# A change to a kernel

A Trainium2 kernel in Tile for eight cores. Each change is traced through the code before it is run; then its result is given, and at the end why.

## The inputs

From the reference program:

~~~python
kernel_name = 'mk_adj_resnorm_d1_adj_512_d124f0'
_drawn_inputs = setup_float32
def setup_float32(seed: int = 0):
    np.random.seed(seed)
    _w = jnp.asarray
    def _rec_inputs():
        import jax
        import jax.numpy as jnp
        _gk = jax.random.key(0)
        x = -0.0005963 + 1.001 * jax.random.normal(jax.random.fold_in(_gk, 1), (3327, 512), jnp.float32)
        _w = (1.0 + jnp.arange(3327, dtype=jnp.float32)) ** -0.5
        _w = _w / _w.mean()
        _pij = jnp.clip(0.00480914 * _w[:, None] * _w[None, :], 0.0, 1.0)
        _a = jax.random.uniform(jax.random.fold_in(_gk, 2), (3327, 3327)) < _pij
        _af = _a.astype(jnp.float32)
        adj = _af
        return x, adj
    x, adj = _rec_inputs()
    def _L0_gnn_setup():
        import jax, jax.numpy as jnp
        import numpy as np
        N = 6144
        D_IN = 512
        D_OUT = 512
        DENSITY = 0.005
        key = jax.random.key(0)
        ks = jax.random.split(key, 12)
        x = jax.random.normal(ks[0], (N, D_IN), dtype=jnp.float32)
        adj_a = (jax.random.uniform(ks[1], (N, N)) < DENSITY).astype(jnp.float32)
        adj_b = (jax.random.uniform(ks[2], (N, N)) < DENSITY).astype(jnp.float32)
        W_sa = jax.random.normal(ks[3], (D_IN, D_OUT), dtype=jnp.float32) * (1.414 / np.sqrt(D_IN + D_OUT))
        a_sa = jax.random.normal(ks[4], (1, 2 * D_OUT), dtype=jnp.float32) * (1.414 / np.sqrt(1 + 2 * D_OUT))
        stdv = 1.0 / np.sqrt(D_OUT)
        W_gcnb = jax.random.uniform(ks[5], (D_IN, D_OUT), minval=-stdv, maxval=stdv, dtype=jnp.float32)
        b_gcnb = jax.random.uniform(ks[6], (D_OUT,), minval=-stdv, maxval=stdv, dtype=jnp.float32)
        s = 1.0 / np.sqrt(2 * D_IN)
        Wa = jax.random.uniform(ks[7], (1, 2 * D_IN), minval=-s, maxval=s, dtype=jnp.float32)
        ba = jax.random.uniform(ks[8], (1,), minval=-s, maxval=s, dtype=jnp.float32)
        Wb = jax.random.uniform(ks[9], (1, 2 * D_IN), minval=-s, maxval=s, dtype=jnp.float32)
        bb = jax.random.uniform(ks[10], (1,), minval=-s, maxval=s, dtype=jnp.float32)
        return {'x': x, 'adj_a': adj_a, 'adj_b': adj_b, 'W_sa': W_sa, 'a_sa': a_sa, 'W_gcnb': W_gcnb, 'b_gcnb': b_gcnb, 'Wa': Wa, 'ba': ba, 'Wb': Wb, 'bb': bb}
    _L0_gnn_all = _L0_gnn_setup()
    _L0_gnn_in = {k: v for k, v in _L0_gnn_all.items() if k in ('W_sa', 'a_sa', 'W_gcnb', 'b_gcnb', 'Wa', 'ba', 'Wb', 'bb', )}
    del _L0_gnn_all
    return {
        "x": x,
        "adj": adj,
        "L0_gnn_W_sa": _L0_gnn_in["W_sa"],
        "L0_gnn_a_sa": _L0_gnn_in["a_sa"],
        "L0_gnn_W_gcnb": _L0_gnn_in["W_gcnb"],
        "L0_gnn_b_gcnb": _L0_gnn_in["b_gcnb"],
        "L0_gnn_Wa": _L0_gnn_in["Wa"],
        "L0_gnn_ba": _L0_gnn_in["ba"],
        "L0_gnn_Wb": _L0_gnn_in["Wb"],
        "L0_gnn_bb": _L0_gnn_in["bb"],
    }
def setup_float32(seed=0):
    import zlib
    import numpy as np
    out = dict(_drawn_inputs(seed))
    spreads = {}
    factors = {'L0_gnn_a_sa': 3.283, 'L0_gnn_b_gcnb': 21.63, 'L0_gnn_Wa': 3.196}
    for name, (base, spread) in spreads.items():
        noise = np.random.default_rng([zlib.crc32(name.encode()), seed]).standard_normal(out[name].shape)
        drawn = base * np.exp(spread * noise) if base else spread * noise
        out[name] = jnp.asarray(drawn.astype(out[name].dtype))
    for name, factor in factors.items():
        out[name] = (out[name] * factor).astype(out[name].dtype)
    return out
def setup_inputs():
    return {k: jnp.asarray(v).astype(jnp.bfloat16) for k, v in setup_float32(0).items()}
~~~

## The kernel

This version passes the check below.

~~~python
from contextlib import ExitStack
from concourse import bass, mybir
from concourse.expressions import smax, smin
N = 3327
D = 512
NB = 26
RI = 416
JG = 832
TILES = [(0, 128), (128, 128), (256, 96), (352, 64)]
XCH = [(0, 4), (4, 8), (8, 14), (14, 20), (20, 26)]
ACH = [(0, 8), (8, 16), (16, 26)]
F32 = mybir.dt.float32
BF = mybir.dt.bfloat16
I16 = mybir.dt.int16
AF = mybir.ActivationFunctionType
OP = mybir.AluOpType
ET = mybir.EngineType
def input_shard_spec():
    return {}
def kernel(tc, ins, outs):
    with ExitStack() as es:
        body(tc, ins, outs, es)
def body(tc, ins, outs, es):
    nc = tc.nc
    x, adj = ins["x"], ins["adj"]
    wsa, asa = ins["L0_gnn_W_sa"], ins["L0_gnn_a_sa"]
    wg, bg = ins["L0_gnn_W_gcnb"], ins["L0_gnn_b_gcnb"]
    Wa, ba, Wb, bb = ins["L0_gnn_Wa"], ins["L0_gnn_ba"], ins["L0_gnn_Wb"], ins["L0_gnn_bb"]
    out = outs[0]
    def jbase(a):
        return JG * a - (1 if a >= 1 else 0)
    big = es.enter_context(tc.sbuf_pool(name="big", bufs=1))
    wk = es.enter_context(tc.sbuf_pool(name="wk", bufs=2))
    sm = es.enter_context(tc.sbuf_pool(name="sm", bufs=1))
    ps_misc = es.enter_context(tc.psum_pool(name="ps_misc", bufs=2))
    ps_st = es.enter_context(tc.psum_pool(name="ps_st", bufs=2))
    ps_acc = es.enter_context(tc.psum_pool(name="ps_acc", bufs=1))
    es.enter_context(tc.manual_schedule(engines={ET.PE, ET.DVE, ET.Activation, ET.Pool, ET.SP}))
    xs = big.tile([128, NB, D], BF, name="xs")
    adjn = big.tile([128, 13, JG], BF, name="adjn")
    at = big.tile([128, NB, RI], BF, name="at")
    ex = big.tile([128, NB, RI], BF, name="ex")
    ws = big.tile([128, 4, D], BF, name="ws")
    wgs = big.tile([128, 4, D], BF, name="wgs")
    bg_b = sm.tile([128, D], BF, name="bg_b")
    wrow = sm.tile([24, 128], BF, name="wrow")
    gbias = sm.tile([128, 2], BF, name="gbias")
    ident_f = sm.tile([128, 128], F32, name="ident_f")
    ident = sm.tile([128, 128], BF, name="ident")
    ones_f = sm.tile([128, 1], F32, name="ones_f")
    acc = sm.tile([128, 2, RI], F32, name="acc")
    mhalf = sm.tile([128, 1], F32, name="mhalf")
    nc.gpsimd.memset(ident_f[:], 1.0)
    nc.gpsimd.affine_select(out=ident_f[:], in_=ident_f[:], compare_op=OP.is_equal, fill=0.0,
                            base=0, pattern=[[-1, 128]], channel_multiplier=1)
    nc.vector.tensor_copy(ident[:], ident_f[:])
    nc.gpsimd.memset(ones_f[:], 1.0)
    nc.gpsimd.memset(mhalf[:], -0.5)
    nc.scalar.dma_start(out=ws[:], in_=wsa[:, :].rearrange("(t p) o -> p t o", p=128))
    nc.scalar.dma_start(out=wrow[0:8, :], in_=asa[0, :].rearrange("(t p) -> t p", p=128))
    nc.scalar.dma_start(out=wrow[8:16, :], in_=Wa[0, :].rearrange("(t p) -> t p", p=128))
    nc.scalar.dma_start(out=wrow[16:24, :], in_=Wb[0, :].rearrange("(t p) -> t p", p=128))
    nc.scalar.preload_act_table(AF.Exp)
    def load_x(eng, c):
        b0, b1 = XCH[c]
        for a in range(4):
            r0 = jbase(a) + 32 * b0
            eng.dma_start(
                out=xs[32 * a:32 * a + 32, b0:b1, :],
                in_=x[r0:r0 + 32 * (b1 - b0), :].rearrange("(b c) d -> c b d", c=32))
    def load_adj(eng, c):
        b0, b1 = ACH[c]
        for a in range(4):
            c0 = jbase(a) + 32 * b0
            eng.dma_start(
                out=adjn[32 * a:32 * a + 32, :, 32 * b0:32 * b1],
                in_=adj[bass.ds(st, RI), c0:c0 + 32 * (b1 - b0)].rearrange("(g r) c -> r g c", r=32))
    pid = nc.sync.partition_id()
    st = nc.sync.snap(smax(smin(pid * RI - smin(pid >> 1, 1), 7 * RI - 1), 0), min_val=0, max_val=7 * RI - 1)
    xo = []
    for t, (i0, n) in enumerate(TILES):
        xt = sm.tile([128, D], BF, name=f"xo{t}")
        nc.sync.dma_start(out=xt[:n, :], in_=x[bass.ds(st + i0, n), :])
        xo.append(xt)
    load_adj(nc.sync, 0)
    load_x(nc.sync, 0)
    load_x(nc.sync, 1)
    load_adj(nc.sync, 1)
    load_x(nc.sync, 2)
    load_adj(nc.sync, 2)
    load_x(nc.sync, 3)
    load_x(nc.sync, 4)
    nc.sync.dma_start(out=wgs[:], in_=wg[:, :].rearrange("(t p) o -> p t o", p=128))
    nc.sync.dma_start(out=gbias[:, 0:1], in_=ba[None, :].partition_broadcast(128))
    nc.sync.dma_start(out=gbias[:, 1:2], in_=bb[None, :].partition_broadcast(128))
    nc.sync.dma_start(out=bg_b[:], in_=bg[None, :].partition_broadcast(128))
    aw = sm.tile([128, 24], BF, name="aw")
    wtt = sm.tile([128, 4, D], BF, name="wtt")
    pw = ps_misc.tile([128, 1024], BF, name="pm")
    nc.tensor.transpose(pw[:, :24], wrow[:, :], ident[:24, :24])
    nc.scalar.copy(aw[:], pw[:, :24])
    for q in range(2):
        pq = ps_st.tile([128, 2, D], BF, name="pst")
        for k in range(2):
            for dt in range(4):
                ot = 2 * q + k
                nc.tensor.transpose(pq[:, k, 128 * dt:128 * dt + 128], ws[:, dt, 128 * ot:128 * ot + 128], ident[:, :])
        if q == 0:
            nc.scalar.copy(wtt[:, 0:2, :], pq[:])
        else:
            nc.vector.tensor_copy(wtt[:, 2:4, :], pq[:])
    pv = ps_misc.tile([128, 4, 2], F32, name="pm")
    for dt in range(4):
        for ot in range(4):
            nc.tensor.matmul(pv[:, dt, :], wtt[:, ot, 128 * dt:128 * dt + 128], aw[:, ot:ot + 5:4],
                             start=(ot == 0), stop=(ot == 3))
    vf = sm.tile([128, 4, 2], F32, name="vf")
    vhl = sm.tile([128, 4, 2, 2], BF, name="vhl")
    nc.vector.tensor_copy(vf[:], pv[:])
    nc.vector.tensor_copy(vhl[:, :, :, 0], vf[:])
    nc.vector.tensor_tensor(vhl[:, :, :, 1], vf[:], vhl[:, :, :, 0], OP.subtract)
    psA = [ps_acc.tile([128, D], F32, name=f"psA{dt}") for dt in range(4)]
    def mm_a(b, dt):
        nc.tensor.matmul(psA[dt][:, :RI], xs[:, b, 128 * dt:128 * dt + 128], at[:, b, :],
                         start=(b == 0), stop=(b == NB - 1))
    def transpose_adj(b):
        nc.vector.transpose(
            at[:, b:b + 2, :].rearrange("p b (g r) -> p g b r", r=32),
            adjn[:, :, 32 * b:32 * b + 64].rearrange("p g (b r) -> p g b r", r=32))
    xT = sm.tile([128, 4, RI], BF, name="xT")
    for h in range(2):
        pt = ps_st.tile([128, 2, D], BF, name="pst")
        for k in range(2):
            dt = 2 * h + k
            for t, (i0, n) in enumerate(TILES):
                nc.tensor.transpose(pt[:, k, i0:i0 + n], xo[t][:n, 128 * dt:128 * dt + 128], ident[:n, :n])
        nc.scalar.copy(xT[:, 2 * h:2 * h + 2, :], pt[:, :, :RI])
    psr = ps_misc.tile([32, 13, 2], F32, name="pm")
    for q in range(13):
        for dt in range(4):
            nc.tensor.matmul(psr[:, q, :], xT[:, dt, 32 * q:32 * q + 32], vhl[:, dt, 1, :],
                             start=(dt == 0), stop=(dt == 3))
    srm = sm.tile([32, 13], F32, name="srm")
    srh = sm.tile([32, 13], F32, name="srh")
    nc.vector.tensor_copy(srh[:], psr[:, :, 0])
    nc.vector.tensor_tensor(srm[:], srh[:], psr[:, :, 1], OP.add)
    srg = sm.tile([32, 8, 13], F32, name="srg")
    with tc.collective(replica_groups=[list(range(8))], shared_outs=[srg[:]], sems=1) as cc:
        (recv,) = cc.sems
        inc = cc.remote_dma_broadcast_einops(srg[:], srm[:], remote_sem=recv, repeat="R p f -> S p R f")
        cc.wait_inc(recv, inc, acquire=[srg[:]])
    nc.vector.memset(adjn[32:64, :, 0:1], 0.0)
    for b in range(0, 8, 2):
        transpose_adj(b)
    for b in range(0, 2):
        for dt in range(4):
            mm_a(b, dt)
    psl = ps_misc.tile([128, D], F32, name="pm")
    for k in range(8):
        nc.tensor.matmul(psl[:, :RI], vhl[:, k // 2, 0, k % 2:k % 2 + 1].to_broadcast([128, 128]), xT[:, k // 2, :],
                         start=(k == 0), stop=(k == 7))
    slb = sm.tile([128, RI], F32, name="slb")
    nc.scalar.mul(slb[:], psl[:, :RI], 0.99)
    sr = sm.tile([128, NB], F32, name="sr")
    sr01 = sm.tile([128, NB], F32, name="sr01")
    sr99 = sm.tile([128, NB], F32, name="sr99")
    srm01 = sm.tile([128, NB], F32, name="srm01")
    for a in range(4):
        nc.scalar.copy(sr[32 * a:32 * a + 32, :].rearrange("p (h f) -> p h f", h=2), srg[:, 2 * a:2 * a + 2, :])
    nc.vector.tensor_scalar(sr01[:], sr[:], 0.01, None, OP.mult)
    nc.vector.tensor_scalar(sr99[:], sr[:], 0.99, None, OP.mult)
    nc.vector.tensor_scalar(srm01[:], sr[:], -0.01, None, OP.mult)
    y2 = sm.tile([128, 4, RI], BF, name="y2")
    def make_e(b0):
        tmp = wk.tile([128, 2, RI], F32, name="tmp")
        mk = wk.tile([128, 2, RI], I16, name="mk")
        b = b0 + 1
        nc.vector.tensor_scalar(tmp[:, 0, :], slb[:], sr[:, b0:b0 + 1], sr01[:, b0:b0 + 1], OP.add, OP.max)
        nc.scalar.activation(tmp[:, 1, :], slb[:], AF.Relu, bias=sr99[:, b:b + 1], scale=1.0)
        nc.scalar.activation(ex[:, b, :], tmp[:, 1, :], AF.Exp, bias=srm01[:, b:b + 1], scale=-1.0)
        nc.scalar.activation(ex[:, b0, :], tmp[:, 0, :], AF.Exp, scale=-1.0)
        nc.vector.tensor_scalar(mk[:], at[:, b0:b0 + 2, :], 0.0, -1.0, OP.not_equal, OP.mult)
        return mk
    def mask_e(b0, mk):
        e16 = ex[:, b0:b0 + 2, :].bitcast(I16)
        nc.vector.tensor_tensor(e16, e16, mk[:], OP.bitwise_and)
        if b0 == 0:
            nc.gpsimd.tensor_copy(acc[:], ex[:, b0:b0 + 2, :])
        else:
            nc.gpsimd.tensor_tensor(acc[:], acc[:], ex[:, b0:b0 + 2, :], OP.add)
    for b in range(2, 8):
        for dt in range(4):
            mm_a(b, dt)
    prev = None
    for k in range(13):
        mk = make_e(2 * k)
        if k < 9:
            transpose_adj(8 + 2 * k)
            if k < 7:
                for b in (8 + 2 * k, 9 + 2 * k):
                    for dt in range(4):
                        mm_a(b, dt)
            if k == 8:
                for dt in range(4):
                    for b in range(NB - 4, NB):
                        mm_a(b, dt)
        if prev is not None:
            mask_e(*prev)
        prev = (2 * k, mk)
        if k == 10:
            for dt in range(4):
                nc.scalar.copy(y2[:, dt, :], psA[dt][:, :RI])
    mask_e(*prev)
    half = sm.tile([128, 2], F32, name="half")
    nc.vector.tensor_scalar(half[:], gbias[:], 0.5, None, OP.mult)
    gates, bts, eps = [], [], []
    def stage_b(t):
        i0, n = TILES[t]
        pb = ps_st.tile([128, D], F32, name="pst")
        for dt in range(4):
            nc.tensor.matmul(pb[:n, :], y2[:, dt, i0:i0 + n], wgs[:, dt, :], start=(dt == 0), stop=(dt == 3))
        pg = ps_misc.tile([128, D], F32, name="pm")
        for dt in range(4):
            nc.tensor.matmul(pg[:n, 2:3], xT[:, dt, i0:i0 + n], vhl[:, dt, 0, 0:1], start=(dt == 0), stop=(dt == 3))
        for dt in range(4):
            nc.tensor.matmul(pg[:n, 0:2], xT[:, dt, i0:i0 + n], aw[:, 12 + dt:21 + dt:8], start=(dt == 0), stop=False)
        for dt in range(4):
            nc.tensor.matmul(pg[:n, 0:2], y2[:, dt, i0:i0 + n], aw[:, 8 + dt:17 + dt:8], start=False, stop=(dt == 3))
        g = sm.tile([128, 2], F32, name=f"g{t}")
        for q in range(2):
            nc.scalar.activation(g[:n, q:q + 1], pg[:n, q:q + 1], AF.Tanh, bias=half[:n, q:q + 1], scale=0.5)
        nc.vector.tensor_scalar(g[:n, :], g[:n, :], 0.5, 0.5, OP.mult, OP.add)
        ep = sm.tile([128, 1], F32, name=f"ep{t}")
        nc.scalar.activation(ep[:n, :], pg[:n, 2:3], AF.Exp, scale=0.01)
        bt = sm.tile([128, D], F32, name=f"bt{t}")
        nc.scalar.activation(bt[:n, :], pb[:n, :], AF.Copy, scale=g[:n, 1:2])
        nc.vector.scalar_tensor_tensor(bt[:n, :], bg_b[:n, :], g[:n, 1:2], bt[:n, :], OP.mult, OP.add)
        eps.append(ep)
        gates.append(g)
        bts.append(bt)
    everys = [sm.tile([n, 8, D], BF, name=f"every{t}") for t, (i0, n) in enumerate(TILES)]
    cc = es.enter_context(tc.collective(replica_groups=[list(range(8))], shared_outs=[e[:] for e in everys], sems=4))
    def stage_a(t, pe):
        i0, n = TILES[t]
        y1 = wk.tile([128, 4, 128], BF, name="y1")
        nc.vector.tensor_copy(y1[:, 0:2, :n], pe[:, 0:2, :])
        nc.scalar.copy(y1[:, 2:4, :n], pe[:, 2:4, :])
        pd = ps_misc.tile([128, D], F32, name="pm")
        for k in range(2):
            nc.tensor.matmul(pd[:n, 0:1], acc[:, k, i0:i0 + n], ones_f[:, 0:1], start=(k == 0), stop=(k == 1))
        sa = sm.tile([128, 1], F32, name=f"sa{t}")
        nc.vector.tensor_scalar(sa[:n, :], eps[t][:n, :], 1e-5, pd[:n, 0:1], OP.mult, OP.add)
        nc.vector.reciprocal(sa[:n, :], sa[:n, :])
        nc.vector.tensor_tensor(sa[:n, :], sa[:n, :], gates[t][:n, 0:1], OP.mult)
        pz = ps_st.tile([128, D], F32, name="pst")
        for dt in range(4):
            nc.tensor.matmul(pz[:n, :], y1[:, dt, :n], ws[:, dt, :], start=(dt == 0), stop=(dt == 3))
        z = wk.tile([128, D], F32, name="z")
        nc.vector.scalar_tensor_tensor(z[:n, :], pz[:n, :], sa[:n, :], bts[t][:n, :], OP.mult, OP.add)
        nc.scalar.activation(z[:n, :], z[:n, :], AF.Tanh, scale=0.5)
        y = wk.tile([128, D], F32, name="y")
        nc.vector.scalar_tensor_tensor(y[:n, :], z[:n, :], 0.5, xo[t][:n, :], OP.mult, OP.add)
        stt = sm.tile([128, 6], F32, name=f"st{t}")
        nc.vector.bn_stats(stt[:n, :], y[:n, :])
        mv = sm.tile([128, 2], F32, name=f"mv{t}")
        nc.vector.bn_aggr(mv[:n, :], stt[:n, :])
        rs = sm.tile([128, 1], F32, name=f"rs{t}")
        nc.vector.tensor_scalar(rs[:n, :], mv[:n, 1:2], 1e-5, None, OP.add)
        nc.gpsimd.tensor_tensor(rs[:n, :], rs[:n, :], mhalf[:n, :], OP.pow)
        res = sm.tile([n, D], BF, name=f"res{t}")
        nc.vector.tensor_scalar(res[:, :], y[:n, :], mv[:n, 0:1], rs[:n, :], OP.subtract, OP.mult)
        every = everys[t]
        inc = cc.remote_dma_broadcast_einops(every[:], res[:], remote_sem=cc.sems[t], repeat="R p f -> S p R f")
        cc.wait_inc(cc.sems[t], inc, acquire=[every[:]])
        nc.sync.dma_start(out=out[i0:i0 + n, :], in_=every[:, 0, :])
        nc.sync.dma_start(out=out[RI:2 * RI, :][i0:i0 + n, :], in_=every[:, 1, :])
        nc.sync.dma_start(out=out[2 * RI - 1:N, :].rearrange("(r q) d -> q r d", r=6)[i0:i0 + n],
                          in_=every[:, 2:8, :])
    for t in range(4):
        stage_b(t)
    pend = None
    for t, (i0, n) in enumerate(TILES):
        pe = ps_acc.tile([128, 4, n], F32, name=f"psA{t}")
        for b in range(NB):
            for dt in range(4):
                nc.tensor.matmul(pe[:, dt, :], xs[:, b, 128 * dt:128 * dt + 128], ex[:, b, i0:i0 + n],
                                 start=(b == 0 and dt == 0), stop=(b == NB - 1), skip_group_check=True)
            if t > 0 and b == 7:
                stage_a(*pend)
        pend = (t, pe)
    stage_a(*pend)
~~~

## The check

Each version is built for the chip and then run in the instruction-level simulator with its race detector on. The run must end, and the outputs must be finite and agree with the reference within bounds. A version can fail by a data race, a semaphore race, a deadlock, NaN or inf, wrong values, a read of memory that it has not written, or a refusal by the build. The simulator fills memory that was never written with NaN and refuses most reads of bytes that still belong to an earlier tile. Tile gives a tile its slot at its first write; tiles of one tag take their slots in the order in which the code first writes them, while other ready work may be reordered; a deadlock over slots is found when the kernel is built.

## Change 1, to the kernel above

~~~diff
--- before.py
+++ after.py
@@ -32,7 +32,7 @@
     big = es.enter_context(tc.sbuf_pool(name="big", bufs=1))
     wk = es.enter_context(tc.sbuf_pool(name="wk", bufs=2))
     sm = es.enter_context(tc.sbuf_pool(name="sm", bufs=1))
-    ps_misc = es.enter_context(tc.psum_pool(name="ps_misc", bufs=2))
+    ps_misc = es.enter_context(tc.psum_pool(name="ps_misc", bufs=1))
     ps_st = es.enter_context(tc.psum_pool(name="ps_st", bufs=2))
     ps_acc = es.enter_context(tc.psum_pool(name="ps_acc", bufs=1))
     es.enter_context(tc.manual_schedule(engines={ET.PE, ET.DVE, ET.Activation, ET.Pool, ET.SP}))
@@ -43,23 +43,22 @@
     ws = big.tile([128, 4, D], BF, name="ws")
     wgs = big.tile([128, 4, D], BF, name="wgs")
     bg_b = sm.tile([128, D], BF, name="bg_b")
-    wrow = sm.tile([24, 128], BF, name="wrow")
+    arow = sm.tile([8, 128], BF, name="arow")
+    wrow = sm.tile([16, 128], BF, name="wrow")
     gbias = sm.tile([128, 2], BF, name="gbias")
     ident_f = sm.tile([128, 128], F32, name="ident_f")
     ident = sm.tile([128, 128], BF, name="ident")
     ones_f = sm.tile([128, 1], F32, name="ones_f")
     acc = sm.tile([128, 2, RI], F32, name="acc")
-    mhalf = sm.tile([128, 1], F32, name="mhalf")
     nc.gpsimd.memset(ident_f[:], 1.0)
     nc.gpsimd.affine_select(out=ident_f[:], in_=ident_f[:], compare_op=OP.is_equal, fill=0.0,
                             base=0, pattern=[[-1, 128]], channel_multiplier=1)
     nc.vector.tensor_copy(ident[:], ident_f[:])
+    mhalf = sm.tile([128, 1], F32, name="mhalf")
     nc.gpsimd.memset(ones_f[:], 1.0)
     nc.gpsimd.memset(mhalf[:], -0.5)
     nc.scalar.dma_start(out=ws[:], in_=wsa[:, :].rearrange("(t p) o -> p t o", p=128))
-    nc.scalar.dma_start(out=wrow[0:8, :], in_=asa[0, :].rearrange("(t p) -> t p", p=128))
-    nc.scalar.dma_start(out=wrow[8:16, :], in_=Wa[0, :].rearrange("(t p) -> t p", p=128))
-    nc.scalar.dma_start(out=wrow[16:24, :], in_=Wb[0, :].rearrange("(t p) -> t p", p=128))
+    nc.scalar.dma_start(out=arow[:, :], in_=asa[0, :].rearrange("(t p) -> t p", p=128))
     nc.scalar.preload_act_table(AF.Exp)
     def load_x(eng, c):
         b0, b1 = XCH[c]
@@ -91,14 +90,21 @@
     load_x(nc.sync, 3)
     load_x(nc.sync, 4)
     nc.sync.dma_start(out=wgs[:], in_=wg[:, :].rearrange("(t p) o -> p t o", p=128))
+    nc.sync.dma_start(out=wrow[0:8, :], in_=Wa[0, :].rearrange("(t p) -> t p", p=128))
+    nc.sync.dma_start(out=wrow[8:16, :], in_=Wb[0, :].rearrange("(t p) -> t p", p=128))
     nc.sync.dma_start(out=gbias[:, 0:1], in_=ba[None, :].partition_broadcast(128))
     nc.sync.dma_start(out=gbias[:, 1:2], in_=bb[None, :].partition_broadcast(128))
     nc.sync.dma_start(out=bg_b[:], in_=bg[None, :].partition_broadcast(128))
-    aw = sm.tile([128, 24], BF, name="aw")
+    pwm = ps_misc.tile([128, 128], F32, name="pm")
+    for _ in range(36):
+        nc.tensor.matmul(pwm[:, :], ident[:, :], ident[:, :], start=True, stop=True)
+    av = sm.tile([128, 8], BF, name="av")
+    aw = sm.tile([128, 16], BF, name="aw")
     wtt = sm.tile([128, 4, D], BF, name="wtt")
+    xT = sm.tile([128, 4, RI], BF, name="xT")
     pw = ps_misc.tile([128, 1024], BF, name="pm")
-    nc.tensor.transpose(pw[:, :24], wrow[:, :], ident[:24, :24])
-    nc.scalar.copy(aw[:], pw[:, :24])
+    nc.tensor.transpose(pw[:, :8], arow[:, :], ident[:8, :8])
+    nc.scalar.copy(av[:], pw[:, :8])
     for q in range(2):
         pq = ps_st.tile([128, 2, D], BF, name="pst")
         for k in range(2):
@@ -109,10 +115,20 @@
             nc.scalar.copy(wtt[:, 0:2, :], pq[:])
         else:
             nc.vector.tensor_copy(wtt[:, 2:4, :], pq[:])
+    for h in range(2):
+        pt = ps_acc.tile([128, 2, D], BF, name=f"psA{h}")
+        for k in range(2):
+            dt = 2 * h + k
+            for t, (i0, n) in enumerate(TILES):
+                nc.tensor.transpose(pt[:, k, i0:i0 + n], xo[t][:n, 128 * dt:128 * dt + 128], ident[:n, :n])
+        if h == 0:
+            nc.scalar.copy(xT[:, 0:2, :], pt[:, :, :RI])
+        else:
+            nc.vector.tensor_copy(xT[:, 2:4, :], pt[:, :, :RI])
     pv = ps_misc.tile([128, 4, 2], F32, name="pm")
     for dt in range(4):
         for ot in range(4):
-            nc.tensor.matmul(pv[:, dt, :], wtt[:, ot, 128 * dt:128 * dt + 128], aw[:, ot:ot + 5:4],
+            nc.tensor.matmul(pv[:, dt, :], wtt[:, ot, 128 * dt:128 * dt + 128], av[:, ot:ot + 5:4],
                              start=(ot == 0), stop=(ot == 3))
     vf = sm.tile([128, 4, 2], F32, name="vf")
     vhl = sm.tile([128, 4, 2, 2], BF, name="vhl")
@@ -123,18 +139,13 @@
     def mm_a(b, dt):
         nc.tensor.matmul(psA[dt][:, :RI], xs[:, b, 128 * dt:128 * dt + 128], at[:, b, :],
                          start=(b == 0), stop=(b == NB - 1))
+    def mm_a4(b):
+        for dt in range(4):
+            mm_a(b, dt)
     def transpose_adj(b):
         nc.vector.transpose(
             at[:, b:b + 2, :].rearrange("p b (g r) -> p g b r", r=32),
             adjn[:, :, 32 * b:32 * b + 64].rearrange("p g (b r) -> p g b r", r=32))
-    xT = sm.tile([128, 4, RI], BF, name="xT")
-    for h in range(2):
-        pt = ps_st.tile([128, 2, D], BF, name="pst")
-        for k in range(2):
-            dt = 2 * h + k
-            for t, (i0, n) in enumerate(TILES):
-                nc.tensor.transpose(pt[:, k, i0:i0 + n], xo[t][:n, 128 * dt:128 * dt + 128], ident[:n, :n])
-        nc.scalar.copy(xT[:, 2 * h:2 * h + 2, :], pt[:, :, :RI])
     psr = ps_misc.tile([32, 13, 2], F32, name="pm")
     for q in range(13):
         for dt in range(4):
@@ -142,6 +153,8 @@
                              start=(dt == 0), stop=(dt == 3))
     srm = sm.tile([32, 13], F32, name="srm")
     srh = sm.tile([32, 13], F32, name="srh")
+    nc.vector.memset(adjn[32:64, :, 0:1], 0.0)
+    transpose_adj(0)
     nc.vector.tensor_copy(srh[:], psr[:, :, 0])
     nc.vector.tensor_tensor(srm[:], srh[:], psr[:, :, 1], OP.add)
     srg = sm.tile([32, 8, 13], F32, name="srg")
@@ -149,36 +162,38 @@
         (recv,) = cc.sems
         inc = cc.remote_dma_broadcast_einops(srg[:], srm[:], remote_sem=recv, repeat="R p f -> S p R f")
         cc.wait_inc(recv, inc, acquire=[srg[:]])
-    nc.vector.memset(adjn[32:64, :, 0:1], 0.0)
-    for b in range(0, 8, 2):
+    for b in range(2, 12, 2):
         transpose_adj(b)
-    for b in range(0, 2):
-        for dt in range(4):
-            mm_a(b, dt)
+    mm_a4(0)
+    mm_a4(1)
     psl = ps_misc.tile([128, D], F32, name="pm")
     for k in range(8):
         nc.tensor.matmul(psl[:, :RI], vhl[:, k // 2, 0, k % 2:k % 2 + 1].to_broadcast([128, 128]), xT[:, k // 2, :],
                          start=(k == 0), stop=(k == 7))
     slb = sm.tile([128, RI], F32, name="slb")
     nc.scalar.mul(slb[:], psl[:, :RI], 0.99)
+    for b in range(2, 12):
+        mm_a4(b)
     sr = sm.tile([128, NB], F32, name="sr")
     sr01 = sm.tile([128, NB], F32, name="sr01")
     sr99 = sm.tile([128, NB], F32, name="sr99")
     srm01 = sm.tile([128, NB], F32, name="srm01")
     for a in range(4):
         nc.scalar.copy(sr[32 * a:32 * a + 32, :].rearrange("p (h f) -> p h f", h=2), srg[:, 2 * a:2 * a + 2, :])
+    nc.vector.tensor_scalar(sr99[:], sr[:], 0.99, None, OP.mult)
     nc.vector.tensor_scalar(sr01[:], sr[:], 0.01, None, OP.mult)
-    nc.vector.tensor_scalar(sr99[:], sr[:], 0.99, None, OP.mult)
     nc.vector.tensor_scalar(srm01[:], sr[:], -0.01, None, OP.mult)
     y2 = sm.tile([128, 4, RI], BF, name="y2")
+    half = sm.tile([128, 2], F32, name="half")
+    gates, bts, eps = [], [], []
     def make_e(b0):
         tmp = wk.tile([128, 2, RI], F32, name="tmp")
         mk = wk.tile([128, 2, RI], I16, name="mk")
         b = b0 + 1
         nc.vector.tensor_scalar(tmp[:, 0, :], slb[:], sr[:, b0:b0 + 1], sr01[:, b0:b0 + 1], OP.add, OP.max)
         nc.scalar.activation(tmp[:, 1, :], slb[:], AF.Relu, bias=sr99[:, b:b + 1], scale=1.0)
+        nc.scalar.activation(ex[:, b0, :], tmp[:, 0, :], AF.Exp, scale=-1.0)
         nc.scalar.activation(ex[:, b, :], tmp[:, 1, :], AF.Exp, bias=srm01[:, b:b + 1], scale=-1.0)
-        nc.scalar.activation(ex[:, b0, :], tmp[:, 0, :], AF.Exp, scale=-1.0)
         nc.vector.tensor_scalar(mk[:], at[:, b0:b0 + 2, :], 0.0, -1.0, OP.not_equal, OP.mult)
         return mk
     def mask_e(b0, mk):
@@ -188,44 +203,26 @@
             nc.gpsimd.tensor_copy(acc[:], ex[:, b0:b0 + 2, :])
         else:
             nc.gpsimd.tensor_tensor(acc[:], acc[:], ex[:, b0:b0 + 2, :], OP.add)
-    for b in range(2, 8):
-        for dt in range(4):
-            mm_a(b, dt)
-    prev = None
-    for k in range(13):
-        mk = make_e(2 * k)
-        if k < 9:
-            transpose_adj(8 + 2 * k)
-            if k < 7:
-                for b in (8 + 2 * k, 9 + 2 * k):
-                    for dt in range(4):
-                        mm_a(b, dt)
-            if k == 8:
-                for dt in range(4):
-                    for b in range(NB - 4, NB):
-                        mm_a(b, dt)
-        if prev is not None:
-            mask_e(*prev)
-        prev = (2 * k, mk)
-        if k == 10:
-            for dt in range(4):
-                nc.scalar.copy(y2[:, dt, :], psA[dt][:, :RI])
-    mask_e(*prev)
-    half = sm.tile([128, 2], F32, name="half")
-    nc.vector.tensor_scalar(half[:], gbias[:], 0.5, None, OP.mult)
-    gates, bts, eps = [], [], []
-    def stage_b(t):
+    def mm_e(pe, b, i0, n):
+        for dt in range(4):
+            nc.tensor.matmul(pe[:, dt, :], xs[:, b, 128 * dt:128 * dt + 128], ex[:, b, i0:i0 + n],
+                             start=(b == 0 and dt == 0), stop=(b == NB - 1), skip_group_check=True)
+    pes = [ps_acc.tile([128, 4, TILES[0][1]], F32, name="psE")]
+    def stage_b_pe(t, pgall):
         i0, n = TILES[t]
         pb = ps_st.tile([128, D], F32, name="pst")
         for dt in range(4):
             nc.tensor.matmul(pb[:n, :], y2[:, dt, i0:i0 + n], wgs[:, dt, :], start=(dt == 0), stop=(dt == 3))
-        pg = ps_misc.tile([128, D], F32, name="pm")
+        pg = pgall[:, t, :]
         for dt in range(4):
             nc.tensor.matmul(pg[:n, 2:3], xT[:, dt, i0:i0 + n], vhl[:, dt, 0, 0:1], start=(dt == 0), stop=(dt == 3))
         for dt in range(4):
-            nc.tensor.matmul(pg[:n, 0:2], xT[:, dt, i0:i0 + n], aw[:, 12 + dt:21 + dt:8], start=(dt == 0), stop=False)
-        for dt in range(4):
-            nc.tensor.matmul(pg[:n, 0:2], y2[:, dt, i0:i0 + n], aw[:, 8 + dt:17 + dt:8], start=False, stop=(dt == 3))
+            nc.tensor.matmul(pg[:n, 0:2], xT[:, dt, i0:i0 + n], aw[:, 4 + dt:13 + dt:8], start=(dt == 0), stop=False)
+        for dt in range(4):
+            nc.tensor.matmul(pg[:n, 0:2], y2[:, dt, i0:i0 + n], aw[:, dt:9 + dt:8], start=False, stop=(dt == 3))
+        return pb, pg
+    def stage_b_post(t, pb, pg):
+        i0, n = TILES[t]
         g = sm.tile([128, 2], F32, name=f"g{t}")
         for q in range(2):
             nc.scalar.activation(g[:n, q:q + 1], pg[:n, q:q + 1], AF.Tanh, bias=half[:n, q:q + 1], scale=0.5)
@@ -238,6 +235,45 @@
         eps.append(ep)
         gates.append(g)
         bts.append(bt)
+    prev = None
+    sb = {}
+    for k in range(13):
+        mk = make_e(2 * k)
+        if k < 7:
+            transpose_adj(12 + 2 * k)
+            if k < 5:
+                mm_a4(12 + 2 * k)
+                mm_a4(13 + 2 * k)
+            if k == 6:
+                for dt in range(4):
+                    for b in range(NB - 4, NB):
+                        mm_a(b, dt)
+                paw = ps_misc.tile([128, 16], BF, name="pm")
+                nc.tensor.transpose(paw[:, :], wrow[:, :], ident[:16, :16])
+        if k == 8:
+            nc.scalar.copy(aw[:], paw[:])
+            nc.scalar.copy(y2[:, 0, :], psA[0][:, :RI])
+            nc.vector.tensor_copy(y2[:, 1, :], psA[1][:, :RI])
+        if k == 9:
+            nc.scalar.copy(y2[:, 2, :], psA[2][:, :RI])
+            nc.vector.tensor_copy(y2[:, 3, :], psA[3][:, :RI])
+            nc.vector.tensor_scalar(half[:], gbias[:], 0.5, None, OP.mult)
+        if prev is not None:
+            mask_e(*prev)
+        prev = (2 * k, mk)
+        if k >= 2:
+            for b in (2 * k - 4, 2 * k - 3):
+                mm_e(pes[0], b, *TILES[0])
+        if k == 9:
+            pgall = ps_acc.tile([128, 4, 4], F32, name="psA0")
+            sb[0] = stage_b_pe(0, pgall)
+        if k == 11:
+            sb[1] = stage_b_pe(1, pgall)
+    mask_e(*prev)
+    stage_b_post(0, *sb[0])
+    stage_b_post(1, *sb[1])
+    for b in range(22, 26):
+        mm_e(pes[0], b, *TILES[0])
     everys = [sm.tile([n, 8, D], BF, name=f"every{t}") for t, (i0, n) in enumerate(TILES)]
     cc = es.enter_context(tc.collective(replica_groups=[list(range(8))], shared_outs=[e[:] for e in everys], sems=4))
     def stage_a(t, pe):
@@ -265,8 +301,7 @@
         mv = sm.tile([128, 2], F32, name=f"mv{t}")
         nc.vector.bn_aggr(mv[:n, :], stt[:n, :])
         rs = sm.tile([128, 1], F32, name=f"rs{t}")
-        nc.vector.tensor_scalar(rs[:n, :], mv[:n, 1:2], 1e-5, None, OP.add)
-        nc.gpsimd.tensor_tensor(rs[:n, :], rs[:n, :], mhalf[:n, :], OP.pow)
+        nc.gpsimd.scalar_tensor_tensor(rs[:n, :], mv[:n, 1:2], 1e-5, mhalf[:n, :], OP.add, OP.pow)
         res = sm.tile([n, D], BF, name=f"res{t}")
         nc.vector.tensor_scalar(res[:, :], y[:n, :], mv[:n, 0:1], rs[:n, :], OP.subtract, OP.mult)
         every = everys[t]
@@ -276,16 +311,18 @@
         nc.sync.dma_start(out=out[RI:2 * RI, :][i0:i0 + n, :], in_=every[:, 1, :])
         nc.sync.dma_start(out=out[2 * RI - 1:N, :].rearrange("(r q) d -> q r d", r=6)[i0:i0 + n],
                           in_=every[:, 2:8, :])
-    for t in range(4):
-        stage_b(t)
-    pend = None
+    pe = pes[0]
     for t, (i0, n) in enumerate(TILES):
+        if t == 0:
+            continue
+        prev_pe = pe
         pe = ps_acc.tile([128, 4, n], F32, name=f"psA{t}")
         for b in range(NB):
-            for dt in range(4):
-                nc.tensor.matmul(pe[:, dt, :], xs[:, b, 128 * dt:128 * dt + 128], ex[:, b, i0:i0 + n],
-                                 start=(b == 0 and dt == 0), stop=(b == NB - 1), skip_group_check=True)
-            if t > 0 and b == 7:
-                stage_a(*pend)
-        pend = (t, pe)
-    stage_a(*pend)
+            mm_e(pe, b, i0, n)
+            if t == 1 and b in (2, 6):
+                u = 2 if b == 2 else 3
+                sb[u] = stage_b_pe(u, pgall)
+                stage_b_post(u, *sb[u])
+            if b == (9 if t == 1 else 5):
+                stage_a(t - 1, prev_pe)
+    stage_a(3, pe)
~~~

### Trace

1. The hunks, in the diff's order.
 - `ps_misc` goes from 2 buffers to 1.
 - `wrow` splits into `arow` [8,128] and `wrow` [16,128]; the `Wa` and `Wb` loads move to the sync queue; `mhalf` is declared later.
 - 36 matmuls are added into `pwm` (tag pm). `aw` becomes `av` [128,8] plus a later `aw` [128,16].
 - The `xT` transposes move earlier, into tags psA0 and psA1. The second copy goes to VectorE.
 - The memset of `adjn` and `transpose_adj(0)` move ahead of the `srh` copy. Blocks 2..11 are transposed next, and blocks 2..11 of `mm_a` run before the main loop.
 - The main loop is re-indexed, and the tile-0 accumulation is folded into it under the new tag psE.
 - `stage_b` splits in two; `pg` becomes a slice of one `pgall` (tag psA0).
 - `rs` becomes one `gpsimd.scalar_tensor_tensor`.
 - The tail loop skips t=0 and runs `stage_b` 2 and 3 inside t=1.

2. PSUM space. Before: pm 2, pst 2, psA0..3 4, so 8 banks. After: pm 1, pst 2, psA0..3 plus psE 5, so 8 again. `pt` [128,2,512] bf16 is 2048 bytes, `pes[0]` [128,4,128] fp32 is 2048, `pw` [128,1024] bf16 is 2048. Each fits one bank, and eight banks exist.

3. Does one pm slot deadlock? First writes in order: `pwm`, `pw`, `pv`, `psr`, `psl`, `paw`, then four `pd`.
 - `pwm` has only TensorE writers, so `pw` follows once they finish.
 - `pw` is freed by `nc.scalar.copy(av[:], pw[:, :8])`, which waits for nothing later on PE.
 - `pv` is freed by the `vf` copy. VectorE reaches it after the `wtt[:, 2:4]` and `xT[:, 2:4]` copies, whose PE transposes are issued before `pv`.
 - `psr` is freed by `srh` and `srm`. VectorE runs the memset and `transpose_adj(0)` first; these wait on the `adjn` loads alone.
 - `psl` is freed by the `slb` multiply, `paw` by the `aw` copy at k=8, and each `pd` by its `sa` operation.
 No freeing instruction sits behind a PE instruction that needs the slot.

4. Tag psA. psA0 carries `pt` h=0, `psA[0]`, then `pgall`. `pt` is freed by the ScalarE `xT` copy before `mm_a(0,0)`. `psA[0]` is freed by `nc.scalar.copy(y2[:, 0, :], psA[0][:, :RI])` at k=8, and `pgall` is first written at k=9. psA1 carries `pt` h=1, `psA[1]`, then `pe` of t=1; the `y2[:, 1, :]` copy frees it at k=8. psA2 and psA3 are freed at k=9. All three are freed well before the tail loop.

5. Tag pst: `pq` twice, `pb0` (k=9), `pb1` (k=11), `pb2`, `pb3`, `pz0`.. `pb2` needs `pb0` freed; `stage_b_post(0, ...)` precedes the tail. `pb3` needs `pb1`, freed by post 1. `pz0` at t=1, b=9 needs `pb2`, whose post runs at b=2. No cycle appears.

6. Weight columns. `av[:, ot:ot+5:4]` gives ot and ot+4, for ot=3 columns 3 and 7 of 8. In the new `aw`, Wa is 0..7 and Wb is 8..15. `aw[:, 4 + dt:13 + dt:8]` at dt=3 is 7:16:8, so 7 and 15; the old 15 and 23 minus 8. `aw[:, dt:9 + dt:8]` at dt=0 gives 0 and 8. Same values. `wrow` is written by two sync DMAs before its transpose in program order.

7. The adjacency blocks. Before the loop blocks 0..11 are transposed. In the loop `transpose_adj(12 + 2 * k)` for k=0..6 gives 12..24. `mm_a4` covers 0, 1, 2..11, then 12..21 for k=0..4, and 22..25 at k=6, after the transposes at k=5 and k=6. All 26 occur once, start at 0, stop at 25. The memset of column 0 on partitions 32..63 still follows the chunk-0 load and precedes `transpose_adj(0)`, so the duplicated column 831 stays zero.

8. Is `ex` read before masking? At k, `mm_e` reads pair k-2; `mask_e(*prev)` masks pair k-1 at that same trip. At k=2 blocks 0 and 1 were masked at k=1. At k=12 blocks 20 and 21 were masked at k=11. Blocks 22..25 come after the last `mask_e`. Every read follows its mask, and Tile orders the engines. The make_e swap of two Exp calls writes disjoint rows.

9. `pes[0]`: only b=0, dt=0 has `start`. The Trainium skill on PSUM says a first_mm clears the bits of the bank over the written quadrants, and that later matmuls overwrite where bits are clear. M is 128, so dt 1..3 overwrite at b=0 and add afterwards. Intervening starts hit other banks.

10. Four tiles now share `pgall`'s bank. Could t=1's `start` at k=11 damage t=0, not yet read? t=0's groups are closed by `stop` at k=9; PSUM clears bits, not data, by the same page. The columns are disjoint: 4t..4t+2. Within one t, the column-2 group closes before the 0:2 group opens, and 0:2 stays open across eight consecutive matmuls with no other start. Could ScalarE read t=0 or t=2 while PE writes another t? That is one bank, a collision hazard, but both accesses are to one tile, and Tile orders any same-bank pair of two engines within a tensor. Post 0 and 1 depend on writes issued earlier, so no cycle.

11. Stage inputs. `half` is written at k=9, ahead of post 0. `eps`, `gates`, `bts` are appended in order 0, 1, 2, 3; post 3 runs at t=1, b=6. `stage_a(0, pes[0])` at b=9, `stage_a(1)` at t=2, b=5, `stage_a(2)` at t=3, then `stage_a(3, pe)`. Each receives the matching accumulator with 26 blocks done.

12. The new Pool operation: (var + 1e-5) pow -0.5, with `mv`, `mhalf` and `rs` all in SBUF, so the ban on GpSimd in PSUM is not touched. The arithmetic equals the pair removed. Pow on Pool already runs in the old line; whether the combined form is accepted there, the Trainium skill does not say. `mhalf` is filled by the earlier Pool memset.

13. Weighing up. No fault was found in slots, coverage, columns or first reads. The riskiest new access is the shared `pgall` bank; closed groups and same-tile bank ordering close it. The Pool `scalar_tensor_tensor` leaves a small chance of a refusal. The forecast is a pass.

Verdict before the run: it passes the check (chance of passing: 83 in 100).

### Result

The version was refused by the build.

~~~text
ValueError: I-907: Engine Pool is invalid for TensorScalarPtr instruction. Must be DVE. A scalar_tensor_tensor runs only on the Vector engine (DVE), and the compiler refuses the program. Use nc.vector.scalar_tensor_tensor
~~~

## Trying a fix

Step 12 named the combined Pool form as the open point. The refusal, "Engine Pool is invalid for TensorScalarPtr instruction", belongs to `nc.gpsimd.scalar_tensor_tensor(rs[:n, :], mv[:n, 1:2], 1e-5, mhalf[:n, :], OP.add, OP.pow)`. The repair needs an accepted operation; the removed VectorE add and Pool `tensor_tensor` pow passed before.

~~~diff
--- before.py
+++ after.py
@@ -302,5 +302,6 @@
         nc.vector.bn_aggr(mv[:n, :], stt[:n, :])
         rs = sm.tile([128, 1], F32, name=f"rs{t}")
-        nc.gpsimd.scalar_tensor_tensor(rs[:n, :], mv[:n, 1:2], 1e-5, mhalf[:n, :], OP.add, OP.pow)
+        nc.vector.tensor_scalar(rs[:n, :], mv[:n, 1:2], 1e-5, None, OP.add)
+        nc.gpsimd.tensor_tensor(rs[:n, :], rs[:n, :], mhalf[:n, :], OP.pow)
         res = sm.tile([n, D], BF, name=f"res{t}")
         nc.vector.tensor_scalar(res[:, :], y[:n, :], mv[:n, 0:1], rs[:n, :], OP.subtract, OP.mult)
~~~

The restored pair computes the same (var + 1e-5) to the power -0.5 and was accepted in the passing version; no other `gpsimd.scalar_tensor_tensor` is printed. It adds no tile, so the eight PSUM banks stay as traced. The refusal may have hidden a slot deadlock or a fault around the shared `pgall` bank. Steps 3 to 5 and 10 find none, which leaves a pass likely. Chance of passing: 82 in 100.

The patched version passed the check.

The run confirms that the refused Pool call was the only fault the check finds; it does not show the patched version on a chip. The patch cures the fault by removing the refused instruction. It gives up the fusion in `stage_a`, one part of the change, and keeps the rest. A fused `nc.vector.scalar_tensor_tensor` is the form the message suggests; no run tested it.

## Why change 1 failed

The deciding rule comes from the message: a `scalar_tensor_tensor` runs only on the Vector engine. Before the change the lines kept to it, with the add of 1e-5 as a `tensor_scalar` on VectorE and the power as a two-input `tensor_tensor` on Pool. The other `scalar_tensor_tensor` calls, for `bt`, `z` and `y`, are all on `nc.vector`. Operand memory plays no part, since `rs`, `mv` and `mhalf` are all SBUF tiles.

On a chip. The build refuses this version, so no program exists and nothing reaches a chip.

The trace in hindsight. Step 12 reached the line and failed to decide it. It checked memory space and arithmetic, and took some comfort from "Pow on Pool already runs in the old line". The old line is a `tensor_tensor`; it vouches for the operation `pow` and not for another instruction type on Pool. Step 13 named the chance of a refusal but ranked it small and made the shared `pgall` bank the riskiest access. Signs in the printed code: every other `scalar_tensor_tensor` is on `nc.vector`, and the earlier kernel kept the add on VectorE and passed only the power to Pool.

In step 7 the reading "after the transposes at k=5 and k=6" holds: `transpose_adj(12 + 2 * k)` there starts at blocks 22 and 24, two blocks each, so blocks 22 to 25 are covered. The step credits those four blocks to `mm_a4`; at k=6 the code calls `mm_a` directly, and the coverage is the same. The patched version keeps the PSUM, slot and `pgall` layout that steps 2 to 10 judged sound, and it passed the check.

To carry over. When a change fuses two instructions or moves one to another engine, check that the resulting instruction type is allowed on that engine; that its ALU operation already runs there under another instruction does not show it, and for `scalar_tensor_tensor` the message allows only the Vector engine.
